# A change to a kernel

A Trainium2 kernel in Tile for eight cores. Each change is traced through the code before it is run; then its result is given, and at the end why.

## The inputs

From the reference program:

~~~python
kernel_name = 'mk_cond_resid_d4_seqx_r2_e942bf'
~~~

The reference program's inputs, by name, type and shape, before any split over the cores:

~~~text
x: bfloat16 [32, 128, 512]
cond_1024: bfloat16 [32, 512]
L0_cond_weight: bfloat16 [512, 512]
L1_cond_Wx: bfloat16 [512, 512]
L1_cond_Wh: bfloat16 [512, 512]
L1_cond_b: bfloat16 [512]
L2_cond_base_layer: bfloat16 [512, 512]
L2_cond_w1: bfloat16 [512, 512]
L2_cond_b1: bfloat16 [512]
L2_cond_w2: bfloat16 [512, 8192]
L2_cond_b2: bfloat16 [8192]
L2_cond_ln_g: bfloat16 [512]
L2_cond_ln_b: bfloat16 [512]
L3_cond_Wx: bfloat16 [512, 2048]
L3_cond_Wh: bfloat16 [512, 2048]
L3_cond_b: bfloat16 [2048]
~~~

## The kernel

This version passes the check below.

~~~python
from contextlib import ExitStack
import concourse.bass as bass
import concourse.tile as tile
from concourse import mybir
BF = mybir.dt.bfloat16
F32 = mybir.dt.float32
ALU = mybir.AluOpType
ACT = mybir.ActivationFunctionType
PSUM = bass.MemoryType.PSUM
DRAM = bass.MemoryType.DRAM
ORDERED = {mybir.EngineType.PE, mybir.EngineType.Activation, mybir.EngineType.DVE,
           mybir.EngineType.Pool}
NB = 8
T = 128
GROUPS = [list(range(8))]
BLOCKS = [4] * 6 + [8] * 13
OUTB = [16] * 7 + [8, 4, 2, 1, 1]
L0B = [4, 12] + [16] * 7
SMALL = 6
SPLIT = [1, 2, 1]
BANKS = ["fo|i|g", "fio|g", "fo|i|g"]
ORDER = ("0I1 0I2 0I6 0I4 0I7 0I5 0o0 0i0 2g0 0g0 2f0 2i0 0f0 1i0 2o0 0g2 2f2 1f2 0f2 2i2 0i2 1i2 0o2 2g2 0f1 0i1 0I0 "
         "2f1 1f1 0g1 1f0 2g1 1i1 2i1 1g0 0o1 1g1 1g2 2o1 2o2 1o0 0I3 1o2 1o1").split()
GATE = {"i": 0, "f": 1, "o": 2, "g": 3}
J0 = [sum(SPLIT[:i]) for i in range(len(SPLIT) + 1)]
def place(group, gate):
    return BANKS[group].replace("|", "").index(gate)
def input_shard_spec():
    return {
        "x": (("core_b", "hbm"), None, None),
        "L2_cond_w2": (None, ("core_b", "hbm")),
        "L2_cond_b2": (("core_b", "hbm"),),
    }
def kchunks(h):
    return h.rearrange("(k p) n -> p k n", p=128)
def kernel(tc, ins, outs):
    nc = tc.nc
    out = outs[0]
    x, cond = ins["x"], ins["cond_1024"]
    pid = nc.partition_id()
    es = ExitStack()
    with es:
        const = es.enter_context(tc.tile_pool(name="const", bufs=1))
        dram = es.enter_context(tc.tile_pool(name="dram", bufs=1, space=DRAM))
        recv = []
        for i, n in enumerate(BLOCKS):
            if i < SMALL:
                recv.append(const.tile([128, 8, 40 * n], BF, name=f"recv{i}"))
            else:
                recv.append(dram.tile([8, 128, 40 * n], BF, name=f"recv{i}"))
        land = [dram.tile([8, 128, 4 * n * NB], BF, name=f"land{i}") if n == 16 else
                const.tile([128, 8, 4 * n * NB], BF, name=f"land{i}") for i, n in enumerate(OUTB)]
        fac = const.tile([128, 8, 128], BF, name="fac")
        ident = const.tile([128, 128], BF, name="ident")
        nc.gpsimd.memset(ident[:], 1.0)
        nc.gpsimd.affine_select(out=ident[:], in_=ident[:], pattern=[[-1, 128]], compare_op=ALU.is_equal,
                                fill=0.0, base=0, channel_multiplier=1)
        hello = const.tile([8, 64], BF, name="hello")
        hellos = const.tile([8, 8, 64], BF, name="hellos")
        nc.gpsimd.memset(hello[:], 0.0)
        eps5 = const.tile([32, 1], F32, name="eps5")
        nc.vector.memset(eps5[:], 1e-5)
        ctx = dict(tc=tc, nc=nc, ins=ins, out=out, x=x, cond=cond, pid=pid, recv=recv, land=land, fac=fac,
                   ident=ident, eps5=eps5)
        with tc.collective(replica_groups=GROUPS, sems=2 + len(BLOCKS) + len(OUTB),
                           shared_outs=[t[:] for t in recv + land + [fac, hellos]]) as cc:
            ctx["cc"] = cc
            ctx["sem_fac"] = cc.sems[0]
            ctx["sem_blk"] = cc.sems[1:1 + len(BLOCKS)]
            ctx["sem_out"] = cc.sems[1 + len(BLOCKS):-1]
            def greet():
                cc.remote_dma_broadcast_einops(hellos[:], hello[:], remote_sem=cc.sems[-1], repeat="R p f -> S p R f")
            ctx["greet"] = greet
            with tc.If(pid >= 4) as cmp:
                recurrent(**ctx)
            with cmp.Else():
                front(**ctx)
            cc.wait_inc(cc.sems[-1], 16, acquire=[hellos[:]])
def load_vecs(nc, pool, ins, eng, names):
    n = sum(c for _, c in names)
    vec = pool.tile([n, 128], BF, name="vec")
    o = 0
    for nm, c in names:
        eng.dma_start(out=vec[o:o + c, :], in_=ins[nm].rearrange("(c p) -> c p", p=128))
        o += c
    return vec
def front(tc, nc, ins, out, x, cond, pid, recv, land, fac, ident, eps5, cc, sem_fac, sem_blk, sem_out, greet):
    es = ExitStack()
    with es:
        const = es.enter_context(tc.tile_pool(name="fconst", bufs=1))
        wk = es.enter_context(tc.tile_pool(name="fwk", bufs=2))
        ps1 = es.enter_context(tc.tile_pool(name="fps1", bufs=2, space=PSUM))
        psb = es.enter_context(tc.tile_pool(name="fpsb", bufs=5, space=PSUM))
        es.enter_context(tc.manual_schedule(engines=ORDERED))
        greet()
        cown = const.tile([NB, 512], BF, name="cown")
        nc.sync.dma_start(out=cown[:], in_=cond[bass.ds((pid % 4) * NB, NB), :])
        xa = const.tile([16, NB, 512], BF, name="xa")
        nc.sync.dma_start(out=xa[:], in_=x[:, 0:16, :].rearrange("b t f -> t b f"))
        def ldw(name, src, eng):
            t = const.tile([128, 4, 512], BF, name=name)
            eng.dma_start(out=t[:], in_=kchunks(ins[src]))
            return t
        W0 = ldw("W0", "L0_cond_weight", nc.sync)
        vec = load_vecs(nc, const, ins, nc.sync, (("L1_cond_b", 4), ("L3_cond_b", 16)))
        Wx1 = ldw("Wx1", "L1_cond_Wx", nc.sync)
        Wh1 = ldw("Wh1", "L1_cond_Wh", nc.sync)
        base = ldw("base", "L2_cond_base_layer", nc.sync)
        Wx3 = const.tile([128, 4, 2048], BF, name="Wx3")
        wv = kchunks(ins["L3_cond_Wx"])
        for y in "fiog":
            cs = slice(GATE[y] * 512, GATE[y] * 512 + 512)
            nc.sync.dma_start(out=Wx3[:, :, cs], in_=wv[:, :, cs])
        xb = const.tile([112, NB, 512], BF, name="xb")
        for h in range(2):
            nc.sync.dma_start(out=xb[:, 4 * h:4 * h + 4, :], in_=x[4 * h:4 * h + 4, 16:128, :].rearrange("b t f -> t b f"))
        snd = [const.tile([128, 8, 640], BF, name=f"snd{i}") for i in range(2)]
        eps8 = const.tile([128, 1], F32, name="eps8")
        nc.vector.memset(eps8[:], 1e-8)
        warm = const.tile([128, 1], F32, name="warm")
        nc.scalar.activation(warm[:], eps8[:], ACT.Sqrt)
        mask = const.tile([128, 2 * NB], F32, name="mask")
        nc.gpsimd.memset(mask[:], 1.0)
        nc.gpsimd.affine_select(out=mask[:], in_=mask[:], pattern=[[-8, 2 * NB]], compare_op=ALU.is_ge,
                                fill=0.0, base=0, channel_multiplier=1)
        nc.gpsimd.affine_select(out=mask[:], in_=mask[:], pattern=[[8, 2 * NB]], compare_op=ALU.is_ge,
                                fill=0.0, base=7, channel_multiplier=-1)
        pc = psb.tile([128, 512], F32, name="pc", tag="pb")
        pcb = pc[:].bitcast(BF)
        for c in range(4):
            nc.tensor.transpose(pcb[:, c * NB:(c + 1) * NB], cown[:, c * 128:(c + 1) * 128], ident[:NB, :NB])
        condT = const.tile([128, 4, NB], BF, name="condT")
        nc.vector.tensor_copy(out=condT[:], in_=pcb[:, 0:4 * NB].rearrange("p (c b) -> p c b", c=4))
        ysT = const.tile([128, 4, NB], F32, name="ysT")
        nc.vector.tensor_scalar(out=ysT[:], in0=condT[:], scalar1=float(512 ** -0.5), scalar2=None, op0=ALU.mult)
        ys2 = const.tile([128, 4, NB], BF, name="ys2")
        nc.vector.tensor_mul(out=ys2[:], in0=ysT[:], in1=ysT[:])
        xT = const.tile([128, 4, T, NB], BF, name="xT")
        x1T = const.tile([128, 4, T, NB], BF, name="x1T")
        h1T = const.tile([128, 4, T, NB], BF, name="h1T")
        def xpose_first():
            for h in range(2):
                p = psb.tile([128, 512], F32, name="px", tag="pb")
                pb = p[:].bitcast(BF)
                for b in range(4):
                    for c in range(4):
                        nc.tensor.transpose(pb[:, (b * 4 + c) * 16:(b * 4 + c) * 16 + 16], xa[:, 4 * h + b, c * 128:(c + 1) * 128], ident[:16, :16])
                (nc.scalar.copy if h else nc.vector.tensor_copy)(
                    out=xT[:, :, 0:16, 4 * h:4 * h + 4], in_=pb[:, 0:256].rearrange("p (b c t) -> p c t b", b=4, c=4))
        def xpose_rest(b):
            p = psb.tile([128, 512], F32, name="px", tag="pb")
            pb = p[:].bitcast(BF)
            for c in range(4):
                nc.tensor.transpose(pb[:, c * 112:(c + 1) * 112], xb[:, b, c * 128:(c + 1) * 128], ident[:112, :112])
            (nc.scalar.copy if b % 2 else nc.vector.tensor_copy)(
                out=xT[:, :, 16:128, b], in_=pb[:, 0:448].rearrange("p (c t) -> p c t", c=4))
        xpose_first()
        def bc_t(ap3, n):
            return ap3.unsqueeze(2).to_broadcast([128, 4, n, NB])
        fl = lambda a: a.rearrange("p t b -> p (t b)")
        l1ps = {}
        dT = const.tile([128, 4, NB], F32, name="dT")
        l0_starts = [sum(L0B[:i]) for i in range(len(L0B))]
        def l0_units(blk):
            t0, n = l0_starts[blk], L0B[blk]
            N = n * NB
            cell = {}
            def scale():
                xs = wk.tile([128, 4, 16, NB], BF, name="xs")
                cell["xs"] = xs
                nc.vector.tensor_tensor(out=xs[:, :, 0:n, :], in0=xT[:, :, t0:t0 + n, :], in1=bc_t(ysT[:], n), op=ALU.mult)
            def mm(o):
                if o == 0:
                    cell["ps"] = psb.tile([128, 512], F32, name="p0", tag="pb")
                for k in range(4):
                    nc.tensor.matmul(cell["ps"][:, o * N:(o + 1) * N], lhsT=W0[:, k, o * 128:(o + 1) * 128],
                                     rhs=fl(cell["xs"][:, k, 0:n, :]), start=(o == 0 and k == 0), stop=True, skip_group_check=True)
            def fin():
                tm = wk.tile([128, 4, 16, NB], F32, name="tm0")
                nc.vector.tensor_tensor(out=tm[:, :, 0:n, :], in0=cell["ps"][:, 0:4 * N].rearrange("p (c t b) -> p c t b", c=4, b=NB),
                                        in1=bc_t(dT[:], n), op=ALU.mult)
                nc.vector.tensor_tensor(out=x1T[:, :, t0:t0 + n, :], in0=tm[:, :, 0:n, :], in1=xT[:, :, t0:t0 + n, :], op=ALU.add)
            def l1b():
                p = ps1.tile([128, 4, 16, NB], F32, name="l1p")
                for t in range(t0, t0 + n):
                    l1ps[t] = (p, t - t0)
                cell["p"] = p
                nc.tensor.matmul(p[:, :, 0:n, :].rearrange("p c t b -> p c (t b)"), lhsT=ident[:],
                                 rhs=b1b[:].unsqueeze(2).to_broadcast([128, 4, N]), start=True, stop=True, skip_group_check=True)
            def l1m(o):
                for k in range(4):
                    nc.tensor.matmul(fl(cell["p"][:, o, 0:n, :]), lhsT=Wx1[:, k, o * 128:(o + 1) * 128], rhs=fl(x1T[:, k, t0:t0 + n, :]),
                                     start=False, stop=True, skip_group_check=True)
            u = [scale] + [lambda o=o: mm(o) for o in range(4)]
            f = [fin, l1b] + [lambda o=o: l1m(o) for o in range(4)]
            return u, f
        def l1_step(t):
            p, tt = l1ps[t]
            for o in range(4):
                for k in range(4):
                    rhs = condT[:, k, :] if t == 0 else h1T[:, k, t - 1, :]
                    nc.tensor.matmul(p[:, o, tt, :], lhsT=Wh1[:, k, o * 128:(o + 1) * 128], rhs=rhs,
                                     start=False, stop=True, skip_group_check=True)
            nc.scalar.activation(h1T[:, :, t, :], p[:, :, tt, :], ACT.Tanh)
        Aall = const.tile([128, 4, 128], BF, name="Aall")
        BT = const.tile([128, 2, 128], BF, name="BT")
        def factors():
            for h in range(2):
                nc.vector.tensor_copy(out=Aall[:, :, 64 * h:64 * h + 64], in_=fac[:, 4:6, :].rearrange("p l (c f) -> p (l c) f", c=2))
            pA = psb.tile([128, 512], F32, name="pA", tag="pb")
            pAb = pA[:].bitcast(BF)
            for l in range(2):
                nc.tensor.transpose(pAb[:, l * 128:(l + 1) * 128], fac[:, 6 + l, :], ident[:])
            nc.vector.tensor_copy(out=BT[:], in_=pAb[:, 0:256].rearrange("p (c j) -> p c j", c=2))
        def l2_units(bi, t0, n):
            cell = {}
            N = n * NB
            sb = snd[bi % 2][:].rearrange("p s f -> p (s f)")[:, 0:8 * 40 * n].rearrange("p (s f) -> p s f", s=8)
            xwv = sb[:, 4:8, 0:32 * n].rearrange("p l (g f) -> p g l f", g=16)
            x3v = sb[:, 4:8, 32 * n:40 * n].rearrange("p l (c f) -> p c l f", c=4)
            def wait():
                if bi >= 2:
                    cc.wait_inc(sem_blk[bi - 2], 8, acquire=[recv[bi - 2][:]])
            def add():
                x2 = wk.tile([128, 4, 128], BF, name="x2")
                cell["x2"] = x2
                for c in range(4):
                    v = lambda a: a[:, c, t0:t0 + n, :].rearrange("p t (l b) -> p l t b", b=2)
                    nc.vector.tensor_tensor(out=x2[:, c, 0:N].rearrange("p (l t b) -> p l t b", l=4, b=2), in0=v(x1T), in1=v(h1T), op=ALU.add)
            def low():
                if bi == 0:
                    cc.wait_inc(sem_fac, 8, acquire=[fac[:]])
                    factors()
                p = psb.tile([128, 512], F32, name="pl", tag="pb")
                for k in range(4):
                    nc.tensor.matmul(p[:, 0:N], lhsT=Aall[:, k, :], rhs=cell["x2"][:, k, 0:N], start=(k == 0), stop=(k == 3))
                lm = wk.tile([128, 2, 128], BF, name="lm")
                v = lambda a: a.rearrange("p (l t b) -> p l t b", l=4, b=2)
                for h in range(2):
                    m = mask[:, h * NB:(h + 1) * NB].rearrange("p (l b) -> p l b", b=2).unsqueeze(2).to_broadcast([128, 4, n, 2])
                    nc.vector.tensor_tensor(out=v(lm[:, h, 0:N]), in0=v(p[:, 0:N]), in1=m, op=ALU.mult)
                cell["lm"] = lm
            def mm(o):
                if o == 0:
                    cell["p2"] = psb.tile([128, 512], F32, name="p2", tag="pb")
                p2 = cell["p2"]
                for k in range(4):
                    nc.tensor.matmul(p2[:, o * N:(o + 1) * N], lhsT=base[:, k, o * 128:(o + 1) * 128], rhs=cell["x2"][:, k, 0:N],
                                     start=(o == 0 and k == 0), stop=True, skip_group_check=True)
            def lowmm():
                p2 = cell["p2"]
                for o in range(4):
                    nc.tensor.matmul(p2[:, o * N:(o + 1) * N], lhsT=BT[:, o // 2, :], rhs=cell["lm"][:, o % 2, 0:N],
                                     start=False, stop=True, skip_group_check=True)
                for c in range(4):
                    nc.vector.scalar_tensor_tensor(out=x3v[:, c], in0=cell["x2"][:, c, 0:N].rearrange("p (l f) -> p l f", l=4), scalar=2.0,
                                                   in1=p2[:, c * N:(c + 1) * N].rearrange("p (l f) -> p l f", l=4), op0=ALU.mult, op1=ALU.add)
            def l3(gate, o):
                G = GATE[gate]
                if o == 0:
                    cell["p3"] = psb.tile([128, 512], F32, name="p3", tag="pb")
                    nc.tensor.matmul(cell["p3"][:, 0:4 * N].rearrange("p (j f) -> p j f", j=4), lhsT=ident[:],
                                     rhs=b3b[:, G * 4:G * 4 + 4].unsqueeze(2).to_broadcast([128, 4, N]),
                                     start=True, stop=True, skip_group_check=True)
                p3 = cell["p3"]
                for k in range(4):
                    nc.tensor.matmul(p3[:, o * N:(o + 1) * N].rearrange("p (l f) -> p l f", l=4),
                                     lhsT=Wx3[:, k, G * 512 + o * 128:G * 512 + (o + 1) * 128],
                                     rhs=x3v[:, k], start=False, stop=True, skip_group_check=True)
                if o == 3:
                    for gi in range(len(SPLIT)):
                        g = 4 * J0[gi] + place(gi, gate) * SPLIT[gi]
                        (nc.scalar.copy if bi < 6 and gate in "ig" else nc.vector.tensor_copy)(
                            out=xwv[:, g:g + SPLIT[gi]],
                            in_=p3[:, J0[gi] * N:J0[gi + 1] * N].rearrange("p (j l f) -> p j l f", l=4, j=SPLIT[gi]))
            def send():
                pat = "R p (S f) -> S p R f" if bi < SMALL else "R p (S f) -> S R p f"
                cc.remote_dma_broadcast_einops(recv[bi][:], sb.rearrange("p s f -> p (s f)"), remote_sem=sem_blk[bi], rearrange=pat)
            u = [wait, add] + [lambda o=o: mm(o) for o in range(4)]
            u = u + [low, lowmm] if bi < 4 else u[:4] + [low] + u[4:] + [lowmm]
            u += [lambda g=g, o=o: l3(g, o) for g in "fiog" for o in range(4)] + [send]
            return u
        u, f = l0_units(0)
        W0q = const.tile([128, 4, 512], BF, name="W0q")
        u[0]()
        nc.vector.tensor_mul(out=W0q[:, 0], in0=W0[:, 0], in1=W0[:, 0])
        nc.gpsimd.tensor_mul(out=W0q[:, 1], in0=W0[:, 1], in1=W0[:, 1])
        nc.scalar.activation(W0q[:, 2], W0[:, 2], ACT.Square)
        nc.vector.tensor_mul(out=W0q[:, 3], in0=W0[:, 3], in1=W0[:, 3])
        for g in u[1:]:
            g()
        for s_ in snd:
            nc.gpsimd.memset(s_[:, 0:4, :], 0.0)
        pd = psb.tile([128, 512], F32, name="pd", tag="pb")
        for i, k in enumerate((0, 2, 3, 1)):
            for o in range(4):
                nc.tensor.matmul(pd[:, o * NB:(o + 1) * NB], lhsT=W0q[:, k, o * 128:(o + 1) * 128], rhs=ys2[:, k, :],
                                 start=(o == 0 and i == 0), stop=True, skip_group_check=True)
        pt = psb.tile([128, 512], F32, name="pt", tag="pb")
        ptb = pt[:].bitcast(BF)
        nc.tensor.transpose(ptb[:, 0:20], vec[:], ident[:20, :20])
        vT = const.tile([128, 20], F32, name="vT")
        nc.vector.tensor_copy(out=vT[:], in_=ptb[:, 0:20])
        b1b = const.tile([128, 4], BF, name="b1b")
        nc.vector.tensor_copy(out=b1b[:], in_=vT[:, 0:4])
        b3b = const.tile([128, 16], BF, name="b3b")
        nc.vector.tensor_copy(out=b3b[:], in_=vT[:, 4:20])
        dsq = const.tile([128, 4 * NB], F32, name="dsq")
        nc.scalar.activation(dsq[:], pd[:, 0:4 * NB], ACT.Sqrt, bias=eps8[:])
        nc.scalar.activation(warm[:], eps8[:], ACT.Tanh)
        nc.vector.reciprocal(out=dT[:].rearrange("p c b -> p (c b)"), in_=dsq[:])
        for g in f:
            g()
        u1, f1 = l0_units(1)
        starts = [sum(BLOCKS[:i]) for i in range(len(BLOCKS))]
        plan = {}
        def put(lo, hi, units):
            for i, un in enumerate(units):
                plan.setdefault(lo + i * (hi - lo) // len(units), []).append(un)
        S = lambda t: [lambda: l1_step(t)]
        xp = [lambda b=b: xpose_rest(b) for b in range(NB)]
        u2, f2 = l0_units(2)
        L = [l2_units(bi, starts[bi], BLOCKS[bi]) for bi in range(4)]
        head = S(0) + u1[:2] + S(1) + u1[2:4] + S(2) + u1[4:] + f1[:1] + S(3) + f1[1:]
        head += L[0][:6] + S(4) + L[0][6:7] + S(5) + L[0][7:8] + S(6) + L[0][8:] + S(7)
        head += L[1][:6] + S(8) + L[1][6:7] + S(9) + L[1][7:8] + S(10) + L[1][8:]
        for i in range(4):
            head += S(11 + i) + xp[2 * i:2 * i + 2]
        head += L[2][:6] + u2[:1] + L[2][6:7] + S(15) + L[2][7:8] + u2[1:2] + L[2][8:]
        head += L[3][:6] + u2[2:3] + L[3][6:7] + u2[3:5] + f2[:1] + L[3][7:8] + L[3][8:] + f2[1:]
        for blk in range(3, len(L0B)):
            u, f = l0_units(blk)
            t0 = l0_starts[blk]
            put(t0 - 13, t0 - 8, u)
            put(t0 - 8, t0 - 7, f[:1])
            put(t0 - 6, t0 - 1, f[1:])
        for bi in range(4, len(BLOCKS)):
            us = l2_units(bi, starts[bi], BLOCKS[bi])
            s = starts[bi] + BLOCKS[bi]
            put(s, s + (4 if bi < 6 else 5 if bi < 8 else 7), us)
        for un in head:
            un()
        for t in range(16, T + 64):
            if t < T:
                l1_step(t)
            for un in plan.get(t, []):
                un()
        for bi in range(len(BLOCKS) - 2, len(BLOCKS)):
            cc.wait_inc(sem_blk[bi], 8, acquire=[recv[bi][:]])
        ot = 0
        for i, n in enumerate(OUTB):
            cc.wait_inc(sem_out[i], 8, acquire=[land[i][:]])
            if n == 16:
                lt = wk.tile([128, 4, 512], BF, name="lt")
                nc.sync.dma_start(out=lt[:], in_=land[i][4:8].rearrange("l p f -> p l f"))
                lt = lt[:]
            else:
                lt = land[i][:, 4:8, :]
            cat = wk.tile([128, 4, 16, 32], BF, name="cat")
            lv = lt.rearrange("p l (c t u b) -> p c l t u b", c=4, u=4, b=2)
            cv = cat[:, :, 0:n, :].rearrange("p c t (u l b) -> p c l t u b", u=4, b=2)
            for c in range(4):
                if n == 1:
                    nc.vector.tensor_copy(out=cat[:, c, 0, :].rearrange("p (u l b) -> p u l b", u=4, b=2),
                                          in_=lv[:, c, :, 0].rearrange("p l u b -> p u l b"))
                else:
                    for l in range(4):
                        (nc.gpsimd if l % 2 and n > 4 else nc.vector).tensor_copy(out=cv[:, c, l], in_=lv[:, c, l])
            for t0 in range(0, n, 4):
                nt = min(4, n - t0)
                N = nt * 32
                rows = wk.tile([128, 512], BF, name="rows")
                for h in range(2):
                    p = psb.tile([128, 512], F32, name="po", tag="pb")
                    pb = p[:].bitcast(BF)
                    for c in range(2):
                        nc.tensor.transpose(pb[:N, c * 128:(c + 1) * 128], cat[:, 2 * h + c, t0:t0 + nt, :].rearrange("p t b -> p (t b)"), ident[:])
                    (nc.scalar.copy if h else nc.vector.tensor_copy)(out=rows[:N, 256 * h:256 * h + 256], in_=pb[:N, 0:256])
                nc.sync.dma_start(out=out[:, ot + t0:ot + t0 + nt, :].rearrange("b t f -> t b f"), in_=rows[:N])
            ot += n
def recurrent(tc, nc, ins, out, x, cond, pid, recv, land, fac, ident, eps5, cc, sem_fac, sem_blk, sem_out, greet):
    es = ExitStack()
    with es:
        const = es.enter_context(tc.tile_pool(name="rconst", bufs=1))
        wk = es.enter_context(tc.tile_pool(name="rwk", bufs=2))
        xin = es.enter_context(tc.tile_pool(name="rxin", bufs=3))
        spool = ExitStack()
        psb = spool.enter_context(tc.tile_pool(name="rpsb", bufs=2, space=PSUM))
        es.enter_context(tc.manual_schedule(engines=ORDERED))
        greet()
        condr = const.tile([32, 512], BF, name="condr")
        nc.sync.dma_start(out=condr[:], in_=cond[:, :])
        w1 = const.tile([128, 4, 512], BF, name="w1")
        w1v = kchunks(ins["L2_cond_w1"])
        for k in range(4):
            nc.sync.dma_start(out=w1[:, k, :], in_=w1v[:, k, :])
        vec = load_vecs(nc, const, ins, nc.scalar, (("L2_cond_ln_g", 4), ("L2_cond_ln_b", 4), ("L2_cond_b1", 4)))
        b2 = const.tile([1, 2048], BF, name="b2")
        nc.sync.dma_start(out=b2[:], in_=ins["L2_cond_b2"].rearrange("(o n) -> o n", o=1))
        w2 = const.tile([128, 4, 2048], BF, name="w2")
        w2v = kchunks(ins["L2_cond_w2"])
        for k in range(3):
            nc.sync.dma_start(out=w2[:, k, :], in_=w2v[:, k, :])
        for c in range(2):
            nc.sync.dma_start(out=w2[:, 3, 1024 * c:1024 * c + 1024], in_=w2v[:, 3, 1024 * c:1024 * c + 1024])
        cown = const.tile([NB, 512], BF, name="cown")
        for u in range(4):
            nc.sync.dma_start(out=cown[2 * u:2 * u + 2, :], in_=cond[bass.ds((pid % 4) * 2 + 8 * u, 2), :])
        warm = const.tile([32, 1], F32, name="warm")
        nc.scalar.activation(warm[:], eps5[:], ACT.Sqrt)
        ones = const.tile([1, 32], BF, name="ones")
        nc.vector.memset(ones[:], 1.0)
        xm = const.tile([128, 8, 2, NB, 8], BF, name="xm")
        nc.gpsimd.memset(xm[:, 4:8], 0.0)
        st = const.tile([32, 6], F32, name="bst")
        nc.vector.bn_stats(out=st[:], in_=condr[:])
        mv = const.tile([32, 2], F32, name="mv")
        nc.vector.bn_aggr(out=mv[:], in_=st[:])
        r0 = const.tile([32, 1], F32, name="rstd0")
        nc.scalar.activation(r0[:], mv[:, 1:2], ACT.Sqrt, bias=eps5[:])
        nc.scalar.activation(warm[:], eps5[:], ACT.Gelu)
        rstd = const.tile([32, 1], F32, name="rstd")
        nc.vector.reciprocal(out=rstd[:], in_=r0[:])
        ae = const.tile([32, 512], BF, name="ae")
        nc.vector.tensor_scalar(out=ae[:], in0=condr[:], scalar1=mv[:, 0:1], scalar2=rstd[:, 0:1],
                                op0=ALU.subtract, op1=ALU.mult)
        scr = [psb.tile([128, 512], F32, name="scr", tag="pb")]
        sb0 = scr[0][:].bitcast(BF)
        nc.tensor.transpose(sb0[:, 0:12], vec[:], ident[:12, :12])
        for c in range(4):
            nc.tensor.transpose(sb0[:, 32 + c * 32:64 + c * 32], ae[:, c * 128:(c + 1) * 128], ident[:32, :32])
        vT = const.tile([128, 12], F32, name="vT")
        nc.vector.tensor_copy(out=vT[:], in_=sb0[:, 0:12])
        aeT = const.tile([128, 4, 32], BF, name="aeT")
        for c in range(4):
            nc.vector.tensor_scalar(out=aeT[:, c, :], in0=sb0[:, 32 + c * 32:64 + c * 32], scalar1=vT[:, c:c + 1],
                                    scalar2=vT[:, 4 + c:5 + c], op0=ALU.mult, op1=ALU.add)
        ph = psb.tile([128, 512], F32, name="scr", tag="pb")
        for o in range(4):
            for k in range(4):
                nc.tensor.matmul(ph[:, o * 32:(o + 1) * 32], lhsT=w1[:, k, o * 128:(o + 1) * 128], rhs=aeT[:, k, :],
                                 start=(o == 0 and k == 0), stop=True, skip_group_check=True)
        hT = const.tile([128, 4, 32], BF, name="hT")
        for o in range(4):
            nc.scalar.activation(hT[:, o, :], ph[:, o * 32:(o + 1) * 32], ACT.Gelu, bias=vT[:, 8 + o:9 + o])
        nc.scalar.activation(warm[:], eps5[:], ACT.Sigmoid)
        pw = [psb.tile([128, 8, 4, NB], F32, name=f"pw{c}") for c in range(2)]
        w2p = w2[:].rearrange("p k (c j r) -> p k c r j", c=2, r=8)
        b2p = b2[:].rearrange("o (c j r) -> o c r j", c=2, r=8)
        for k in range(-1, 4):
            for c in range(2):
                for r in range(8):
                    if k < 0:
                        nc.tensor.matmul(pw[c][:, r], lhsT=b2p[:, c, r, :], rhs=ones[:], start=(r == 0), stop=True, skip_group_check=True)
                    else:
                        nc.tensor.matmul(pw[c][:, r], lhsT=w2p[:, k, c, r, :], rhs=hT[:, k, :],
                                         start=False, stop=True, skip_group_check=True)
        for c in range(2):
            nc.vector.tensor_copy(out=xm[:, 0:4, c].rearrange("p s b r -> p r s b"), in_=pw[c][:])
        cc.remote_dma_broadcast_einops(fac[:], xm[:].rearrange("p s c b r -> p (s c b r)"), remote_sem=sem_fac,
                                       rearrange="R p (S f) -> S p R f")
        Wh = const.tile([128, 4, 2048], BF, name="Wh")
        wv = kchunks(ins["L3_cond_Wh"])
        nc.gpsimd.memset(Wh[0:1, :, 0:1], 0.0)
        for k in range(4):
            nc.sync.dma_start(out=Wh[:, k, :], in_=wv[:, k, :])
        pc = psb.tile([128, 512], F32, name="scr", tag="pb")
        pcb = pc[:].bitcast(BF)
        for c in range(4):
            nc.tensor.transpose(pcb[:, c * NB:(c + 1) * NB], cown[:, c * 128:(c + 1) * 128], ident[:NB, :NB])
        condT = const.tile([128, 4, NB], BF, name="condT")
        nc.vector.tensor_copy(out=condT[:], in_=pcb[:, 0:4 * NB].rearrange("p (c b) -> p c b", c=4))
        spool.close()
        psg = es.enter_context(tc.tile_pool(name="rpsg", bufs=1, space=PSUM))
        NG = len(SPLIT)
        bank = {}
        for g in range(NG):
            for part in BANKS[g].split("|"):
                tl_ = psg.tile([128, len(part), SPLIT[g], NB], F32, name=f"G{g}{part}")
                for i, y in enumerate(part):
                    bank[g, y] = (tl_, i, part)
        C = [const.tile([128, SPLIT[g] * NB, 2], F32, name=f"C{g}") for g in range(NG)]
        FI = [const.tile([128, 2, SPLIT[g] * NB, 2], F32, name=f"FI{g}") for g in range(NG)]
        D1 = [const.tile([128, SPLIT[g] * NB, 2], F32, name=f"D1{g}") for g in range(NG)]
        for g in range(NG):
            nc.vector.memset(FI[g][:], 0.0)
            nc.vector.memset(C[g][:], 0.0)
        hs = const.tile([128, 4, T, NB], BF, name="hs")
        x3c = const.tile([128, 4, T, NB], BF, name="x3c")
        xblk = {}
        def arrive(bi, t0):
            n = BLOCKS[bi]
            cc.wait_inc(sem_blk[bi], 8, acquire=[recv[bi][:]])
            if bi < SMALL:
                xblk[bi] = recv[bi][:, 0:4, :]
            else:
                t = xin.tile([128, 4, 640], BF, name="xin")
                nc.sync.dma_start(out=t[:, :, 0:40 * n], in_=recv[bi][0:4].rearrange("R p f -> p R f"))
                xblk[bi] = t[:, :, 0:40 * n]
            for c in range(4):
                src = xblk[bi][:, :, (32 + 2 * c) * n:(34 + 2 * c) * n].rearrange("p R (t b) -> p t R b", b=2)
                nc.gpsimd.tensor_copy(out=x3c[:, c, t0:t0 + n, :].rearrange("p t (R b) -> p t R b", R=4), in_=src)
        flatb = [(g, part) for g in range(NG) for part in BANKS[g].split("|")]
        def step(t, bi, tl):
            xw = xblk[bi][:, :, 0:32 * BLOCKS[bi]].rearrange("p R (g t b) -> p R g t b", g=16, b=2)
            started = set()
            left = {(g, x): NG for g in range(NG) for x in "fiog"}
            sg = {}
            flat = lambda a: a.rearrange("p j b -> p (j b)")
            def init(g, part):
                if (g, part) in started:
                    return
                started.add((g, part))
                i0 = J0[g] * 4 + place(g, part[0]) * SPLIT[g]
                nc.tensor.matmul(bank[g, part[0]][0][:].rearrange("p x j (R b) -> p R (x j) b", b=2), lhsT=ident[:],
                                 rhs=xw[:, :, i0:i0 + SPLIT[g] * len(part), tl, :],
                                 start=True, stop=True, skip_group_check=True)
            for un in ORDER:
                g, x, s = int(un[0]), un[1], int(un[2])
                if x == "I":
                    init(*flatb[s])
                    continue
                n, j0 = SPLIT[g], J0[g]
                tile_, pos, part = bank[g, x]
                init(g, part)
                for j in range(n):
                    col = GATE[x] * 512 + (j0 + j) * 128
                    for k in range(J0[s], J0[s + 1]):
                        nc.tensor.matmul(tile_[:, pos, j, :], lhsT=Wh[:, k, col:col + 128],
                                         rhs=condT[:, k, :] if t == 0 else hs[:, k, t - 1, :],
                                         start=False, stop=True, skip_group_check=True)
                left[(g, x)] -= 1
                joint = bank[g, "f"][2] == bank[g, "i"][2]
                done = left[(g, x)] == 0
                if joint and x in "fi" and left[(g, "f")] == 0 and left[(g, "i")] == 0:
                    nc.scalar.activation(FI[g][:, :, :, 1], tile_[:, 0:2].rearrange("p x j b -> p x (j b)"), ACT.Sigmoid)
                elif not joint and x in "fi" and done:
                    nc.scalar.activation(FI[g][:, "fi".index(x), :, 1], flat(tile_[:, pos]), ACT.Sigmoid)
                elif x == "g" and done:
                    nc.scalar.activation(D1[g][:, :, 0], flat(tile_[:, pos]), ACT.Tanh)
                elif x == "o" and done:
                    sg[g] = wk.tile([128, n * NB], F32, name=f"o{g}")
                    nc.scalar.activation(sg[g][:], flat(tile_[:, pos]), ACT.Sigmoid)
                if x in ("fi" if joint else "f") and left[(g, "f")] == 0 and (not joint or left[(g, "i")] == 0):
                    nc.vector.tensor_tensor(out=D1[g][:, :, 1], in0=FI[g][:, 0, :, 1], in1=C[g][:, :, 1], op=ALU.mult)
                if x in "fig" and not any(left[(g, y)] for y in "fig"):
                    nc.vector.tensor_tensor_scan(out=C[g][:].rearrange("p e two -> p (e two)"),
                                                 data0=FI[g][:, 1].rearrange("p e two -> p (e two)"),
                                                 data1=D1[g][:].rearrange("p e two -> p (e two)"), initial=0.0,
                                                 op0=ALU.mult, op1=ALU.add)
                if not any(left[(g, y)] for y in "fiog"):
                    th = wk.tile([128, n * NB], F32, name=f"th{g}")
                    nc.scalar.activation(th[:], C[g][:, :, 1], ACT.Tanh)
                    nc.vector.tensor_tensor(out=hs[:, j0:j0 + n, t, :], in0=sg[g][:].rearrange("p (j b) -> p j b", b=NB),
                                            in1=th[:].rearrange("p (j b) -> p j b", b=NB), op=ALU.mult)
        def out_block(i, t0, n):
            y = const.tile([128, 4, n * NB], BF, name=f"y{i}")
            fl = lambda a: a[:, :, t0:t0 + n, :].rearrange("p c t b -> p c (t b)")
            (nc.gpsimd if n > 2 else nc.vector).tensor_tensor(out=y[:], in0=fl(x3c), in1=fl(hs), op=ALU.add)
            cc.remote_dma_broadcast_einops(land[i][:], y[:].rearrange("p c f -> p (c f)"), remote_sem=sem_out[i],
                                           repeat="R p f -> S R p f" if n == 16 else "R p f -> S p R f")
        t, oi, ot = 0, 0, 0
        arrive(0, 0)
        starts = [sum(BLOCKS[:i]) for i in range(len(BLOCKS) + 1)]
        for bi, n in enumerate(BLOCKS):
            if bi + 1 < len(BLOCKS):
                arrive(bi + 1, starts[bi + 1])
            for tl in range(n):
                step(t, bi, tl)
                t += 1
                if t == ot + OUTB[oi]:
                    out_block(oi, ot, OUTB[oi])
                    ot += OUTB[oi]
                    oi += 1
        cc.wait_inc(sem_fac, 8, acquire=[fac[:]])
        for i in range(len(OUTB)):
            cc.wait_inc(sem_out[i], 8, acquire=[land[i][:]])
~~~

## The check

Each version is built for the chip and then run in the instruction-level simulator with its race detector on. The run must end, and the outputs must be finite and agree with the reference within bounds. A version can fail by a data race, a semaphore race, a deadlock, NaN or inf, wrong values, a read of memory that it has not written, or a refusal by the build. The simulator fills memory that was never written with NaN and refuses most reads of bytes that still belong to an earlier tile. Tile gives a tile its slot at its first write; tiles of one tag take their slots in the order in which the code first writes them, while other ready work may be reordered; a deadlock over slots is found when the kernel is built.

## Change 1, to the kernel above

~~~diff
--- before.py
+++ after.py
@@ -277,7 +277,7 @@
                 pat = "R p (S f) -> S p R f" if bi < SMALL else "R p (S f) -> S R p f"
                 cc.remote_dma_broadcast_einops(recv[bi][:], sb.rearrange("p s f -> p (s f)"), remote_sem=sem_blk[bi], rearrange=pat)
             u = [wait, add] + [lambda o=o: mm(o) for o in range(4)]
-            u = u + [low, lowmm] if bi < 4 else u[:4] + [low] + u[4:] + [lowmm]
+            u += [low, lowmm]
             u += [lambda g=g, o=o: l3(g, o) for g in "fiog" for o in range(4)] + [send]
             return u
         u, f = l0_units(0)
@@ -311,40 +311,70 @@
         nc.vector.reciprocal(out=dT[:].rearrange("p c b -> p (c b)"), in_=dsq[:])
         for g in f:
             g()
-        u1, f1 = l0_units(1)
         starts = [sum(BLOCKS[:i]) for i in range(len(BLOCKS))]
-        plan = {}
-        def put(lo, hi, units):
-            for i, un in enumerate(units):
-                plan.setdefault(lo + i * (hi - lo) // len(units), []).append(un)
-        S = lambda t: [lambda: l1_step(t)]
-        xp = [lambda b=b: xpose_rest(b) for b in range(NB)]
-        u2, f2 = l0_units(2)
-        L = [l2_units(bi, starts[bi], BLOCKS[bi]) for bi in range(4)]
-        head = S(0) + u1[:2] + S(1) + u1[2:4] + S(2) + u1[4:] + f1[:1] + S(3) + f1[1:]
-        head += L[0][:6] + S(4) + L[0][6:7] + S(5) + L[0][7:8] + S(6) + L[0][8:] + S(7)
-        head += L[1][:6] + S(8) + L[1][6:7] + S(9) + L[1][7:8] + S(10) + L[1][8:]
-        for i in range(4):
-            head += S(11 + i) + xp[2 * i:2 * i + 2]
-        head += L[2][:6] + u2[:1] + L[2][6:7] + S(15) + L[2][7:8] + u2[1:2] + L[2][8:]
-        head += L[3][:6] + u2[2:3] + L[3][6:7] + u2[3:5] + f2[:1] + L[3][7:8] + L[3][8:] + f2[1:]
-        for blk in range(3, len(L0B)):
-            u, f = l0_units(blk)
-            t0 = l0_starts[blk]
-            put(t0 - 13, t0 - 8, u)
-            put(t0 - 8, t0 - 7, f[:1])
-            put(t0 - 6, t0 - 1, f[1:])
-        for bi in range(4, len(BLOCKS)):
-            us = l2_units(bi, starts[bi], BLOCKS[bi])
-            s = starts[bi] + BLOCKS[bi]
-            put(s, s + (4 if bi < 6 else 5 if bi < 8 else 7), us)
-        for un in head:
-            un()
-        for t in range(16, T + 64):
-            if t < T:
-                l1_step(t)
-            for un in plan.get(t, []):
-                un()
+        due = [30.0 + 2.04 * s - (1.5 if i < SMALL else 4.5) for i, s in enumerate(starts)]
+        tasks = []
+        def task(unit, dur, deps, deadline, first=0.0):
+            tasks.append((unit, dur, deps, deadline, first))
+            return len(tasks) - 1
+        block_of = [bi for bi, n in enumerate(BLOCKS) for _ in range(n)]
+        def step_due(t):
+            bi = block_of[t]
+            return due[bi] - (5.0 if BLOCKS[bi] == 4 else 8.0) - 0.9 * (starts[bi] + BLOCKS[bi] - 1 - t)
+        ready = {}
+        steps = {}
+        xps = [task(lambda b=b: xpose_rest(b), 0.16, [], step_due(16) - 6 + 0.3 * b, 30.3) for b in range(NB)]
+        for blk in range(len(L0B)):
+            if blk:
+                u, f = l0_units(blk)
+                t0, n = l0_starts[blk], L0B[blk]
+                d = step_due(t0) - 1
+                prev = [task(u[0], 0.0, [(i, 0.8) for i in xps] if blk > 1 else [], d - 6)]
+                for i in range(4):
+                    prev.append(task(u[1 + i], 0.0033 * n * NB, [(prev[-1], 0.8 if i == 0 else 0.0)], d - 5))
+                fi = task(f[0], 0.0, [(prev[-1], 0.25)], d - 2)
+                prev = task(f[1], 0.0033 * n * NB, [(fi, 1.6)] + ([(steps[l0_starts[blk - 1] - 1], 0.5)] if blk > 1 else []), d)
+                for i in range(4):
+                    prev = task(f[2 + i], 0.0033 * n * NB, [(prev, 0.0)], d)
+                ready[t0] = prev
+            for t in range(l0_starts[blk], l0_starts[blk] + L0B[blk]):
+                deps = [(ready[t], 0.0)] if t in ready else []
+                if t:
+                    deps.append((steps[t - 1], 0.455))
+                steps[t] = task(lambda t=t: l1_step(t), 0.405, deps, step_due(t), 19.0)
+        last = None
+        for bi, n in enumerate(BLOCKS):
+            us = l2_units(bi, starts[bi], n)
+            w = 0.0033 * n * NB
+            deps = [(steps[starts[bi] + n - 1], 0.5)] + ([(last, 0.0)] if last is not None else [])
+            a = task(us[1], 0.0, deps, due[bi] - 4)
+            prev = a
+            for i in range(4):
+                prev = task(us[2 + i], w, [(prev, 0.6 if i == 0 else 0.0)], due[bi] - 3.5)
+            lo = task(us[6], w, [(prev, 0.0)], due[bi] - 3, 24.0)
+            lm = task(us[7], w, [(lo, 0.55)], due[bi] - 2.5)
+            prev = lm
+            for i in range(16):
+                prev = task(us[8 + i], w, [(prev, 0.85 if i == 0 else 0.0)], due[bi] - 0.5, 22.0 + 1.6 * (i // 4))
+                if i == 11:
+                    last = prev
+            wa = task(us[0], 0.0, [(prev, 0.0)], due[bi])
+            task(us[24], 0.0, [(wa, 0.0), (prev, 0.6)], due[bi])
+        done, now, left = {}, 19.0, set(range(len(tasks)))
+        while left:
+            best = None
+            for i in left:
+                if any(j not in done for j, _ in tasks[i][2]):
+                    continue
+                r = max([tasks[i][4]] + [done[j] + lat for j, lat in tasks[i][2]])
+                key = (max(r, now), tasks[i][3], i)
+                if best is None or key < best[0]:
+                    best = (key, i)
+            (start, _, _), i = best
+            tasks[i][0]()
+            now = start + tasks[i][1]
+            done[i] = now
+            left.remove(i)
         for bi in range(len(BLOCKS) - 2, len(BLOCKS)):
             cc.wait_inc(sem_blk[bi], 8, acquire=[recv[bi][:]])
         ot = 0
~~~

### Trace

1. The hunks.
   - Hunk 1: `u += [low, lowmm]` puts the units of every block in the order wait, add, mm×4, low, lowmm, l3×16, send (25 units, indices 0 to 24). It touches `x2`, `lm`, tag `pb`, `snd`.
   - Hunk 2a: `head`, `plan`, `put` and the loop over `range(16, T + 64)` go; `u1, f1` are now made inside the task loop.
   - Hunk 2b: tasks for `xpose_rest`, the L0 blocks 1 to 8, 128 `l1_step`s and 19 L2 blocks, with durations, latencies and deadlines. They touch `xs`, `tm0`, `l1p`, `x2`, `lm`, `pb`, `snd`, `sem_blk`.
   - Hunk 2c: a greedy loop calls the units in the order of `key = (max(r, now), tasks[i][3], i)`. That call order is the program order of PE, ACT, DVE and Pool, since `manual_schedule(engines=ORDERED)` holds.

2. Unit indices. `us[1]` is add, `us[2..5]` mm, `us[6]` low, `us[7]` lowmm, `us[8..23]` l3, `us[0]` wait, `us[24]` send. For L0, `u[0]` is scale, `u[1..4]` mm, `f[0]` fin, `f[1]` l1b, `f[2..5]` l1m. All are called once. The loop variables are bound by `lambda b=b` and `lambda t=t`, and `l2_units` closes over its own parameters. This closes.

3. Data order. Could a step be traced before its data? `steps[t]` depends on `steps[t-1]` and, at a block's first t, on `ready[t0]`, the last l1m. l1m follows l1b and fin. Scales for blk > 1 depend on all of `xps`. L2 add depends on the block's last step; x1T for those t was written before that step. `low` of block 0 calls `factors()` before reading `Aall`, and later blocks follow through `last`. This closes.

4. `x2` and `lm`, two slots each. Block bi's add depends on `last`, the l3 unit with i = 11 of block bi-1, which comes after lowmm of bi-1. The last reader of `x2` is in lowmm, so at most one earlier `x2` can still be awaiting a trace, and in fact none is. This closes.

5. `l1p`, two slots. l1b of blk depends on the last step of blk-2, so the tile of blk-2 has all its accesses traced. This closes.

6. `xs`, from `wk` with bufs=2. Each L0 block's scale does `xs = wk.tile([128, 4, 16, NB], BF, name="xs")` and writes it on DVE; its last readers are the four PE `mm` units. The dependency of scale is `[(i, 0.8) for i in xps] if blk > 1 else []`. Nothing ties scale of blk to mm of blk-2. Question: can a third scale be called before the first one's mm units?
   - Blocks 2 to 8 (t0 = 16, 32, 48, 64, 80, 96, 112) all have the same release time: last xpose plus 0.8.
   - Scale lasts 0.0, so `now` does not move after it. Deadlines come second in the key; the start time comes first.
   - So at any instant where no earlier-deadline task has r ≤ now, the pending scales are called back to back, however far their deadlines lie.

7. Does such an instant come? First trips: step 0 at 19.0 to 19.405, scale 1, then mm and steps 1 to 3, until 22.34. There fin of blk 1 is called; l1b is released only at 23.94 and add of L2 block 0 at 22.84, so the machine model is idle. Idle moments are therefore ordinary.
   - The xposes have first = 30.3 and deadlines from 53.44 - 6 = 47.44; they go in during the gaps around 30 to 36, and the scales are released 0.8 later.
   - A step runs 0.405 and the next is released 0.455 later. One L2 chain is active, apart from the last four l3 of the previous block, and it has latencies 0.55 after low and 0.85 after lowmm. A 0.85 window holds about one step of 0.405 and leaves a remainder.
   - Before scale 2 runs, there is no other L0 work. After it, mm of blk 2 (4 × 0.0033 × 128 = 1.69) and its l1 units help fill, but they too have latencies of 0.8, 0.25 and 1.6. A remainder is left over within a block or so.
   - In the first remainder, scales 3 to 8 (deadlines 69.5, 102.1, … 232.7) are all ready and are called consecutively.

8. What DVE then holds in order: scale 3, 4, 5, 6, 7, 8, then everything traced later. With two `xs` slots, scale 5 waits for mm of blk 3, scale 6 for blk 4, scale 7 for blk 5, scale 8 for blk 6. If mm of blk 2 had not yet been traced, scale 4 would wait for it as well. Waiting across engines is not a cycle by itself: PE may run mm 3, freeing scale 5, and so on. The question is what PE has in front of mm of blk 6.

9. mm of blk 6: t0 = 80, L2 block 13, due = 30 + 2.04·80 - 4.5 = 188.7, step_due = 188.7 - 8 - 6.3 = 174.4, mm deadline 174.4 - 1 - 5 = 168.4. mm of blks 3 to 6 total 16 × 0.42 = 6.8 of filler, and the steps and L2 units near t = 16 to 30 have deadlines of about 50 to 90. So they go ahead of mm 6 whenever ready.
   - An L2 block needs four steps, about 3.4, so a new add (DVE, `x2`) is traced inside that span, after scale 8. Its PE mm, which reads `x2`, is released 0.6 later and traced before mm 6.
   - If blk 2 is still open instead, its fin writes x1T on DVE behind scale 8, and its l1m units (deadline 52.4) read x1T on PE ahead of mm 6.
   - Likewise a low traced after the scales has its `lm` product on DVE behind scale 8, and lowmm on PE reads it.

10. The cycle: the PE matmul reading `x2` (or x1T or `lm`) waits for a DVE write; that write stands behind scale 8 in DVE order; scale 8 waits for an `xs` slot, which frees only after mm of blk 6; mm of blk 6 stands behind that matmul on PE. `manual_schedule` fixes both orders, so no reordering undoes it. The exact units in the cycle depend on the hand timing, but every variant tried closes.

11. `pb`, five slots. p0 of blks 3 to 6 remain open until their fin, which is on DVE behind scale 8. With p2, pl and p3 also drawing on five slots, this gives a second route to the same stall.

12. `snd` and the wait. `us[0]` now follows all writes to `snd[bi % 2]`, while the old order put it before add. Question: do writes of block bi overlap the source read of send bi-2? The printed lines do not show whether the builder orders a later write after a remote DMA's local read. This stays possible, not certain. The Trainium skill's page on DMA says only the full completion count shows that data has landed. The counts are unchanged: each `sem_blk` is waited once per core for 8, with the last two after the loop.

13. Forecast. The riskiest other item is the `snd` overlap, which would show only at run time. The `xs` slot cycle comes from the fixed trace order and does not depend on run-time timing, so it is met when the build places slots. The expected failure is a deadlock over the two `xs` slots, with DVE stopped at a scale called too far ahead.

Verdict before the run: it deadlocks (chance of passing: 9 in 100).

### Result

The version deadlocked.

~~~text
concourse.bass_interp.DeadlockException: Deadlock detected!
Tile xs_14220 (needed by I-14221, InstTensorTensor from kernel.py::171) is waiting for a slot of tag 'xs' (without tag= or offset=, a tile's tag is its name) of pool 'fwk' (bufs=2); all of that tag's slots are held by xs_14216, xs_14218.
If the tiles on a line above must be live at the same time, raise bufs= for their tag or give some of them another tag.
Core 0, ins I-14223, InstTensorTensor from kernel.py::171 deadlocked waiting for instruction I-14221, InstTensorTensor from kernel.py::171 to start in instruction I-14223
Core 0, ins I-14225, InstTensorTensor from kernel.py::171 deadlocked waiting for instruction I-14223, InstTensorTensor from kernel.py::171 to start in instruction I-14225
Core 0, ins I-14270, InstTensorTensor from kernel.py::241 deadlocked waiting for instruction I-14229, InstTensorTensor from kernel.py::171 to start in instruction I-14270
Core 0, ins I-14271, InstTensorTensor from kernel.py::241 deadlocked waiting for instruction I-14270, InstTensorTensor from kernel.py::241 to start in instruction I-14271
Core 0, ins I-14294, InstMatmult from kernel.py::253 deadlocked waiting for instruction I-14270, InstTensorTensor from kernel.py::241 to complete in instruction I-14294
Core 0, ins I-14295, InstMatmult from kernel.py::253 deadlocked waiting for instruction I-14271, InstTensorTensor from kernel.py::241 to complete in instruction I-14295
Core 0, ins I-14295, InstMatmult from kernel.py::253 deadlocked waiting for instruction I-14294, InstMatmult from kernel.py::253 to start in instruction I-14295
Core 0, ins I-14296, InstMatmult from kernels/ti
~~~

## Trying a fix

Steps 6 and 10 found this fault, with step 8's variant: `xs_14220` finds both slots of `xs` held, the later scales up to I-14229 queue behind I-14221, add I-14270 queues behind them, and matmul I-14294 waits for that add. The message is cut after I-14296.

~~~diff
--- before.py
+++ after.py
@@ -330,5 +330,5 @@
                 t0, n = l0_starts[blk], L0B[blk]
                 d = step_due(t0) - 1
-                prev = [task(u[0], 0.0, [(i, 0.8) for i in xps] if blk > 1 else [], d - 6)]
+                prev = [task(u[0], 0.0, [(i, 0.8) for i in xps] + [(fi, 0.0)] if blk > 1 else [], d - 6)]
                 for i in range(4):
                     prev.append(task(u[1 + i], 0.0033 * n * NB, [(prev[-1], 0.8 if i == 0 else 0.0)], d - 5))
~~~

Each scale now follows the previous L0 block's fin, hence its four matmuls, so one `xs` and one `p0` are open at most. Beside `p0`, the tag `pb` holds at most `p2`, `pl` and a `p3`, under five. The dependencies stay acyclic, since `fi` comes from the block before. The remaining risk is `snd` reuse: send bi-2 is ordered before block bi only through deadlines and latencies, which by the printed numbers suffices. Chance of passing: 87 in 100.

The patched version passed the check.

The run confirms that the added `(fi, 0.0)` removes the deadlock; the patched version was not run on a chip. The try's "add I-14270" and "that add" are false: line 241 is the `lm` product in `low`, and I-14294 (line 253) is a matmul of `lowmm`. Its count for `pb` also leaves out `px` and, in `factors()`, `pA`, which draw on the same tag; each is written and copied out within one unit. The patch cures the fault, but gives up calling a scale before the previous block's `fin`. Depending on the last mm unit two blocks back would also free the `xs` slot; no run tested that.

## Why change 1 failed

`xs` comes from pool `fwk` with bufs=2, and `manual_schedule(engines=ORDERED)` keeps DVE and PE in call order. A new scale waits for the last reader of the tile two places earlier. If that reader is called after the scale, nothing in front of it on PE may wait for DVE work called after the scale. Calling the reader first rules this out, and the failing version's scale tasks for blk > 1 carried no such dependency. Block 4's scale waits for block 2's matmuls, and I-14294 on PE waits for a DVE write behind that scale. That block 2's matmuls stand behind I-14294 lies past the cut of the message and is inferred. In the passing kernel `put(t0 - 13, t0 - 8, u)` gave each later scale its own window.

On a chip. The build stops while the instructions are being ordered, so no program exists and nothing reaches a chip.

The trace in hindsight. Steps 6, 9 and 10 decided it: the shared release time, then DVE and PE order closing over the two slots. Of step 9's routes the message shows the last, `lm` on DVE into lowmm on PE. One detail of step 7 is false. Step 7: "In the first remainder, scales 3 to 8" are called, with mm of block 2 as filler after scale 2. The ids from xs_14216 to I-14229, two per scale, make seven, so block 2's scale is in the same run; the first missing slot is block 4's, as step 8's fallback allowed. Step 7's "around 30 to 36" and step 11's second route over `pb` were not established by the run. The patched version keeps the late `us[0]` that step 12 doubted, and it passed, so the `snd` overlap did not show there.

To carry over. When a hand-written order is replaced by a greedy list of tasks under fixed engine order, check that each task writing a rotating tile depends on the last use of the tile bufs places earlier, or else that no use of that tile called behind the write, and nothing in front of such a use on its engine, waits for work called behind the write; deadlines do not hold back a zero-duration task that is already released.
